# A change to a kernel

A Trainium2 kernel in raw Bass. Each change is traced through the code before it is run; then its result is given, and at the end why.

## The inputs

From the reference program:

~~~python
kernel_name = 'mk_conv_attn_hybrid_d4_conv_nhwc768_r4_7e69f8'
~~~

The reference program's inputs, by name, type and shape:

~~~text
x: float32 [8, 16, 16, 192]
L0_conv_qkv_w: float32 [192, 576]
L0_conv_qkv_b: float32 [576]
L0_conv_proj_w: float32 [192, 192]
L0_conv_proj_b: float32 [192]
L0_conv_rel_pos_h: float32 [27, 16]
L0_conv_rel_pos_w: float32 [27, 16]
L0_conv_norm1_w: float32 [192]
L0_conv_norm1_b: float32 [192]
L0_conv_norm2_w: float32 [192]
L0_conv_norm2_b: float32 [192]
L0_conv_fc1_w: float32 [192, 768]
L0_conv_fc1_b: float32 [768]
L0_conv_fc2_w: float32 [768, 192]
L0_conv_fc2_b: float32 [192]
L1_conv_w_qkv: float32 [192, 576]
L1_conv_b_qkv: float32 [576]
L1_conv_w_proj: float32 [192, 192]
L1_conv_b_proj: float32 [192]
L1_conv_rel_pos_h: float32 [63, 16]
L1_conv_rel_pos_w: float32 [63, 16]
L2_attn_W_kqv: float32 [192, 576]
L2_attn_b_kqv: float32 [576]
L2_attn_W_proj: float32 [192, 192]
L2_attn_b_proj: float32 [192]
L2_ffn_router_w: float32 [8, 192]
L2_ffn_w1: float32 [8, 512, 192]
L2_ffn_w2: float32 [8, 192, 512]
L3_attn_w_qkv: float32 [192, 576]
L3_attn_w_out: float32 [192, 192]
L3_attn_b_out: float32 [192]
L3_ffn_w_router: float32 [4, 192]
L3_ffn_gamma1: float32 [192]
L3_ffn_beta1: float32 [192]
L3_ffn_w1: float32 [1344, 192]
L3_ffn_b1: float32 [1344]
L3_ffn_w2: float32 [384, 960]
L3_ffn_b2: float32 [384]
~~~

## The kernel

This version passes the check below. Parts that the changes do not touch are left out, as marked.

~~~python
from contextlib import ExitStack
from itertools import chain
import numpy as np
import concourse.bass as bass
from concourse import mybir
F32 = mybir.dt.float32
BF16 = mybir.dt.bfloat16
ALU = mybir.AluOpType
ACT = mybir.ActivationFunctionType
AX = mybir.AxisListType
B, HH, WW, D = 8, 16, 16, 192
NTOK = HH * WW
HEADS, HD = 12, 16
QUADS, QH = 3, 4
IMGS = 2
TURNS = B // IMGS
T = IMGS * NTOK
TT = T // 128
CH = 96
WS = 14
NPAD = WS * WS
RR = 16
INNER = WS * WS
EDGE = NTOK - INNER
HALF0 = INNER // 2
EB = 2 * WS
MLP = 4 * D
NM = MLP // 128
# ... lines 29 to 35 left out
RING = 2
TURN_LAG, PV_LAG = 2, 3
P_RING = 3
VW = 2 * HD
WL = 2 * QUADS * 128 + D
class Attn:
    def __init__(self, name, scale, rel=0, pad=False, causal=False, act_keeps=False, pairs=False):
        self.name, self.scale, self.rel, self.pad, self.causal = name, scale, rel, pad, causal
        self.pairs = pairs
# ... lines 45 to 52 stand in the diff
PAIRS = 6
VALUE_LAG = 3
PAIR_STEPS = 10
class Signals:
    def __init__(self, nc, ctx, loop, names, per):
        self.sem = {n: ctx.enter_context(nc.semaphore(f"{loop}_{n}")) for n in names}
        self.per = {n: per.get(n, 1) for n in names}
        self.made = dict.fromkeys(names, 0)
class Port:
    def __init__(self, signals):
        self.s = signals
        self.seen = dict.fromkeys(signals.sem, 0)
        self.base = dict(self.seen)
        self.stage(0, 0)
        self.starting = True
    def stage(self, turn, coming=None, rounds=0, looping=False):
        self.turn, self.coming, self.rounds, self.looping = turn, coming, rounds, looping
        self.starting = False
        self.seen["dve_step"] = 0
    def next(self, name, n=1):
        self.seen[name] += n
        return self.s.sem[name], self.rounds * self.s.per[name] + self.seen[name]
    def passed(self, name, n):
        self.seen[name] += n
    def mark(self):
        self.base = dict(self.seen)
    def behind(self, name, n):
        return self.base[name] + n > self.seen[name]
    def to(self, name, n):
        return self.next(name, self.base[name] + n - self.seen[name])
    def ended(self, names, n):
        for name in names:
            self.seen[name] = self.base[name] + n
# ... lines 86 to 91 stand in the diff
NAMES = ["dve_step", "var_ready", "rstd_ready", "rows_ready", "turned", "xt0_ready", "xt1_ready", "q01_mm", "q2k0_mm",
         "k12_mm", "v_mm", "q01_ready", "q2k0_ready", "k12_ready", "v_ready", "rel_mm", "rel0_ready",
# ... lines 94 to 100 stand in the diff
        attend(i)
        while at < hops and at * steps < (i + 1) * hops:
            next(side, None)
            at += 1
    for _ in side:
        pass
# ... lines 107 to 111 left out
def round_a(q, run, jobs, more):
    a0, a1, a2, a3 = jobs
    run(q, L0, 1, a1(q, 0), 12)
    run(q, L1, 0, a1(q, 1), 12)
    run(q, L1, 1, a2(q, 0), 7)
    run(q, L2, 0, a2(q, 1), 7)
    if more:
        run(q, L2, 1, chain(a3(q, 0), a0(q, 0)), 11)
# ... lines 120 to 146 left out
    for hs, ws, at in parts:
# ... lines 148 to 155 left out
def program(nc, a, out, per):
    with ExitStack() as ctx:
        def sb(name, *shape, dt=F32):
            return ctx.enter_context(nc.sbuf_tensor(name, list(shape), dt))
        def sem(name):
            return ctx.enter_context(nc.semaphore(name))
        xall = sb("xall", 128, TURNS * TT, D)
        x = sb("x", 128, TT, D + 1)
        xn = sb("xn", 128, TT, D + 1)
        ou = sb("ou", 128, QUADS, NTOK)
        att = sb("att", 128, 2, D + 1)
        xt = sb("xt", CH + 1, 2, T)
        xp = sb("xp", CH + 1, 2, NTOK)
        qn = sb("qn", 128, QUADS, NTOK)
        qt = sb("qt", 128, IMGS, QUADS, NTOK)
        kz = sb("kz", 128, IMGS, 2, QUADS, NTOK)
        relt = sb("relt", 128, IMGS, QUADS, NTOK)
        ke = sb("ke", 128, IMGS, 2, QUADS, EDGE)
        negmax = sb("negmax", 128, P_RING, 2)
        v = sb("v", 128, IMGS, 3, HEADS, VW)
        ring = sb("ring", 128, 4 * 1024)
        p = ring[:, 0:P_RING * 512].rearrange("p (i k) -> p i k", i=P_RING)
# ... lines 178 to 183 stand in the diff
        mv = sb("mv", 128, TT, 2)
        ve = sb("ve", 128, 4)
        rstd = sb("rstd", 128, 4)
        nhalf = sb("nhalf", 128, 4)
        gsc = sb("gsc", CH + 1, 2)
# ... lines 189 to 204 left out
        gate = sb("gate", 128, IMGS, 2, E3)
        ones = sb("ones", 128, 128)
        order = sb("order", 128, E2)
        tri16 = sb("tri16", 128, 128, dt=BF16)
        ident16 = sb("ident16", 128, 128, dt=BF16)
        zone = sb("zone", 128, 4248)
        hid = zone[:, 0:NM * NTOK].rearrange("p (m t) -> p m t", m=NM)
        hids = [hid, relt[:, :, :, :].rearrange("p i s t -> p (i s) t")]
        z0 = NM * NTOK
        kpadz = zone[:, z0:z0 + 6 * NPAD].rearrange("p (c s k) -> p c s k", c=2, s=QUADS)
        hid2 = zone[:, 0:8 * T].rearrange("p (m t) -> p m t", m=8)
        lx = zone[:, z0:z0 + 772].rearrange("p (i d) -> p i d", i=TT)
        xg = zone[:, z0 + 772:z0 + 1544].rearrange("p (i d) -> p i d", i=TT)
# ... lines 218 to 224 stand in the diff
        moe2 = lw[:, 0:E2 * 4 * D].rearrange("p (e k n) -> p e k n", e=E2, k=4)
        rw = sb("rw", 128, 2 * E2 * I2)
# ... lines 227 to 237 stand in the diff
        ffn2a = rw[0:CH + 1, n3:n3 + 4 * D].rearrange("p (c f n) -> p c f n", c=2, f=2)
        cols = sb("cols", CH + 1, 2, 4)
        gb3 = sb("gb3", 128, 2, D)
        ident = sb("ident", 128, 128)
        par = sb("par", 128, 2, 2)
        vpad = sb("vpad", 98, HEADS, VW)
        winrow = sb("winrow", 128, EDGE)
# ... lines 245 to 247 left out
        rout = sb("rout", CH, 2, E2 + E3)
        ps = ctx.enter_context(nc.psum_tensor("ps", [128, 8, 512], F32))
        ld_x, ld_x_rest, ld_qkv, ld_rel, ld_rest, ld_b, ld_moe, ld_late, ld_ffn = (
            sem(n) for n in ("ld_x", "ld_x_rest", "ld_qkv", "ld_rel", "ld_rest", "ld_b", "ld_moe", "ld_late",
                          "ld_ffn"))
        set_up, const_ready, set_b, ffn2_summed = sem("set_up"), sem("const_ready"), sem("set_b"), sem("ffn2_summed")
        imp_in, imp_mm, imp_step, imp_done, stored = (sem("imp_in"), sem("imp_mm"), sem("imp_step"),
                                                      sem("imp_done"), sem("stored"))
        sa = Signals(nc, ctx, "a", NAMES, per.get("a", {}))
# ... lines 257 to 270 stand in the diff
        def turn_x(t):
            return xall[:, bass.ds(t * TT, TT), :]
        def image_x(t, im):
            return xall[:, bass.ds(t * TT + im * 2, 2), :]
        block = ctx.enter_context(nc.Block())
        @block.sync
        def _(sp):
            tokens = a["x"].rearrange("(t p) d -> p t d", p=128)
            sp.dma_start(xall[:, 0:TT, :], tokens[:, 0:TT, :]).then_inc(ld_x, 16)
            for dst, src in loads_qkv:
                sp.dma_start(dst, src).then_inc(ld_qkv, 16)
            for dst, src in loads_rel:
                sp.dma_start(dst, src).then_inc(ld_rel, 16)
# ... lines 284 to 296 stand in the diff
            with sp.Fori(0, TURNS) as t:
                sp.wait_ge(sbb.sem["turn_end"], (t + 1) * IMGS)
                sp.dma_start(out.rearrange("(t p) d -> p t d", p=128)[:, bass.ds(t * TT, TT), :],
                             turn_x(t)).then_inc(stored, 16)
            sp.wait_ge(stored, 16 * TURNS)
        @block.tensor
        def _(pe):
            def mm(o, w, m, start=True, stop=True):
                return pe.matmul(o, w, m, start=start, stop=stop)
            def turn_over(q, tiles):
                for c in range(2):
                    n = CH + c
                    at = 0
                    for z in tiles:
                        m = z.shape[0]
                        last = pe.transpose(ps[0:n, 6 + c, at:at + m], z[:, c * CH:c * CH + n], ident[0:m, 0:m])
                        at += m
# ... lines 314 to 319 left out
            def qkv(q, l, im):
# ... lines 321 to 357 left out
                if l.rel:
# ... lines 359 to 361 left out
                    for half in range(2):
# ... lines 363 to 365 left out
                        for k in range(8):
                            at = 8 * half + k
                            pe.matmul(oh_[:, :, k, :], rwt[:, 0, at % l.rel, :], qi[:, :, at, :],
                                      start=k == 0, stop=True, skip_group_check=True)
                        for k in range(8):
                            at = 8 * half + k
# ... lines 372 to 375 left out
            def attention(q, l, im):
# ... lines 377 to 381 left out
                def scores(i):
                    head, edge = l.tiles[i]
                    r, s, c = where(head)
                    if i >= RING:
                        if q.behind("exp_done", i - RING + 1):
                            pe.wait_ge(*q.to("exp_done", i - RING + 1))
                    bank = ps[:, i % RING, :]
# ... lines 389 to 396 left out
                    elif l.pad:
                        for half in range(2):
                            o = bank[0:HALF0, half * INNER:(half + 1) * INNER]
                            hs = slice(HALF0 * half, HALF0 * half + HALF0)
# ... lines 401 to 407 left out
                    else:
                        for half in range(2):
                            o = bank[:, half * NTOK:(half + 1) * NTOK]
                            hs = slice(128 * half, 128 * half + 128)
# ... lines 412 to 431 left out
                def turn_p(i):
                    if q.behind("exp_done", i + 1):
                        pe.wait_ge(*q.to("exp_done", i + 1))
                    if i >= 2:
                        if q.behind("pt_done", i - 1):
                            pe.wait_ge(*q.to("pt_done", i - 1))
# ... lines 438 to 443 left out
                def values(i):
                    head, edge = l.tiles[i]
                    if q.behind("pt_done", i + 1):
                        pe.wait_ge(*q.to("pt_done", i + 1))
# ... lines 448 to 450 left out
                    bank, t0 = (2, s * NTOK) if s < 2 else (5, 0)
                    todo = products(i)
                    for n_, (vv, c0, k, tok) in enumerate(todo):
                        last = mm(ps[32 * j:32 * j + 32, bank, t0 + tok:t0 + tok + k], vv,
                                  pt[0:vv.shape[0], i % PV_LAG, c0:c0 + k], n_ == 0, n_ == len(todo) - 1)
                    last.then_inc(*q.adds("pv_mm"))
                def step(i):
                    if i == 0:
                        if l.pad:
                            pe.wait_ge(const_ready, 1)
                            pe.wait_ge(*q.next("rel0_ready"))
                            pe.wait_ge(*q.next("rel1_ready"))
                            pe.wait_ge(*q.next("edge_ready"))
                        elif l.rel:
                            pe.wait_ge(*q.next("rel0_ready"))
                            pe.wait_ge(*q.next("rel1_ready"))
                        q.mark()
                    if i < n:
                        scores(i)
                    if TURN_LAG <= i < n + TURN_LAG:
                        turn_p(i - TURN_LAG)
# ... lines 472 to 481 stand in the diff
                            pe.wait_ge(*q.to("max_done", i))
                    if back is not None:
                        s2 = back // 2
                        if q.behind("shift_done", s2 + 1):
# ... lines 486 to 507 stand in the diff
                        pe.wait_ge(*q.to("max_done", 2 * s + 2))
                    for half in range(2):
                        last = pe.transpose(ps[:, 5, half * 128:half * 128 + 128], neg[:, s % 2, half, :], ident[:, :])
                    last.then_inc(*q.adds("neg_mm"))
                def values(s):
                    if q.behind("exp_done", 2 * s + 2):
# ... lines 514 to 525 stand in the diff
                    if front is not None or back is not None:
                        scores(front, back)
                    if i in (2, 4, 6):
                        shift(i // 2 - 1)
                    if i in (5, 7, 9):
                        values((i - 5) // 2)
                    if i == PAIR_STEPS - 1:
                        q.ended(("max_done", "exp_done"), PAIRS)
                        q.ended(("shift_done",), QUADS)
                return step
            def run(q, l, im, side, hops):
                if l.pairs:
                    slot(PAIR_STEPS, paired(q, l, im), side, hops)
                else:
                    slot(len(l.tiles) + PV_LAG, attention(q, l, im), side, hops)
# ... lines 541 to 551 left out
            def project(q, l, im):
                yield from turn_back(q)
                wait_xt(q)
                for i in range(2):
                    t0 = im * NTOK + i * 128
# ... lines 557 to 573 left out
            def gate_logits(q, w, im):
                n = w.shape[2]
                wait_xt(q)
                for i in range(2):
                    t0 = im * NTOK + i * 128
# ... lines 579 to 588 left out
            def side_a1(q, im):
# ... lines 590 to 605 left out
                mm(ps[0:CH, 6, NTOK:NTOK + 2], ggrp[:, :], gst[:, 0, :]).then_inc(*q.adds("stat_mm"))
                yield
                pe.wait_ge(*q.next("stat_ready"))
                mm(ps[0:CH, 6, NTOK + 2:NTOK + 4], ggrp[:, :], gst[:, 1, :]).then_inc(*q.adds("stat_mm"))
# ... lines 610 to 630 left out
            def side_b1(q, im):
# ... lines 632 to 638 left out
                for e in range(E3):
                    for half in range(2):
                        at = (e % 2) * NTOK + half * 128
# ... lines 642 to 663 left out
            def side_b2(q, im):
# ... lines 665 to 669 left out
                for i in range(2):
# ... lines 671 to 673 left out
                    for c in range(2):
                        t0 = im * NTOK + i * 128
# ... lines 676 to 690 left out
            mm(ps[:, 0, 0:E2], ones[:, :], imp[:, :]).then_inc(imp_mm, 1)
# ... lines 692 to 740 left out
            pe.wait_ge(ld_b, 16 * len(loads_b))
# ... lines 742 to 746 left out
            with pe.Fori(0, TURNS - 1) as t:
                q.stage(t, t + 1, t, True)
                round_b(q, run, jobs, True)
            q.stage(TURNS - 1, rounds=TURNS - 2)
            round_b(q, run, jobs, False)
        @block.scalar
        def _(act):
            def xt0(q, im, w=None):
                act.wait_ge(*q.next("turned", 1))
                q.passed("turned", 1)
                dst, src = xt[0:CH, 0, im * NTOK:(im + 1) * NTOK], ps[0:CH, 6, 0:NTOK]
                sc = {} if w is None else {"scale": cols[0:CH, 0, w:w + 1], "bias": cols[0:CH, 0, w + 1:w + 2]}
                f = ACT.Copy if w is None else ACT.Identity
                ins = act.activation(dst, src, f, **sc)
                if w == 0:
                    for z, pk in by_window(src, xp[0:CH, 0, :]):
                        ins = act.activation(pk, z, f, **sc)
                ins.then_inc(*q.adds("xt0_ready"))
# ... lines 765 to 771 stand in the diff
                act.wait_ge(*q.next("k12_mm"))
                if l.pairs:
                    ins = act.activation(kz[:, im, 0, 1:3, :].rearrange("p s t -> p (s t)"), ps[:, 6, :], ACT.Identity,
                                         scale=l.scale, bias=one16[:, 0:1])
                else:
                    for c in range(2):
                        ins = act.activation(kz[:, im, c, 1:3, :].rearrange("p s t -> p (s t)"), ps[:, 6, :],
# ... lines 779 to 781 left out
                if l.pad:
                    yield
                if l.rel:
                    for half in range(2):
                        act.wait_ge(*q.next("rel_mm"))
                        src = ps[0:64, 6 + half, 0:QUADS * 128].rearrange("p (s t) -> p s t", s=QUADS)
                        dst = relt[0:64, im, :, half * 128:(half + 1) * 128]
                        if l.pad:
                            n = 8 - 2 * half
                            src = src.rearrange("p s (h w) -> p s h w", h=8)[:, :, 0:n, 0:WS]
                            dst = relt[0:64, im, :, 8 * half * WS:(8 * half + n) * WS]
                            dst = dst.rearrange("p s (h w) -> p s h w", h=n)
                        ins = act.activation(dst, src, ACT.Copy)
                    ins.then_inc(*q.adds("rel0_ready"))
                    yield
            def attention(q, l):
                n = len(l.tiles)
                def keep_turned(i):
                    if q.behind("pt_mm", i + 1):
                        act.wait_ge(*q.to("pt_mm", i + 1))
                    if i >= PV_LAG:
                        if q.behind("pv_mm", i - PV_LAG + 1):
                            act.wait_ge(*q.to("pv_mm", i - PV_LAG + 1))
                    bank = ps[:, 3 + i % 2, :]
# ... lines 806 to 811 left out
                    ins.then_inc(*q.adds("pt_done"))
                def step(i):
# ... lines 814 to 817 left out
                    if i < n:
                        if q.behind("max_done", i + 1):
                            act.wait_ge(*q.to("max_done", i + 1))
# ... lines 821 to 823 left out
                        bank = ps[:, i % RING, :]
                        if l.tiles[i][1]:
                            parts = [(EDGE, 0, NTOK, 0)]
                        elif l.pad:
                            parts = [(HALF0, 0, INNER, 0), (HALF0, INNER, INNER, 1)]
                        elif l.causal:
# ... lines 830 to 832 left out
                        for m, at, k, c in parts:
                            ins = act.activation(p[0:m, i % P_RING, at:at + k], bank[0:m, at:at + k], ACT.Exp,
                                                 bias=negmax[0:m, i % P_RING, c:c + 1])
                        ins.then_inc(*q.adds("exp_done"))
                    if i == n + PV_LAG - 1:
                        act.wait_ge(*q.to("pv_mm", n))
                        quads01 = ps[:, 2, :].rearrange("p (s t) -> p s t", s=2)
                        quad2 = ps[:, 5, 0:NTOK].rearrange("p (s t) -> p s t", s=1)
                        for dst, src in ((ou[:, 0:2, :], quads01), (ou[:, 2:3, :], quad2)):
                            for z, pk in by_window(dst, src) if l.pad else [(dst, src)]:
                                ins = act.activation(z, pk, ACT.Copy)
# ... lines 844 to 850 stand in the diff
                    back = i - VALUE_LAG
                    if 0 <= back < PAIRS:
                        if q.behind("st_mm", back + 1):
                            act.wait_ge(*q.to("st_mm", back + 1))
# ... lines 855 to 873 stand in the diff
                for m in range(0, NM, 2):
                    act.wait_ge(*q.next("fc1_mm"))
                    act.activation(z[:, m:m + 2, :].rearrange("p m t -> p (m t)"), ps[:, 6 + m // 2 % 2, :],
                                   func).then_inc(*q.adds("h_ready"))
                yield
            def gate_exp(q, im):
                act.wait_ge(*q.next("gate_in"))
                act.activation(ge[:, 2 * im:2 * im + 2, :], gl[:, 2 * im:2 * im + 2, :], ACT.Exp)\
# ... lines 882 to 1033 left out
        def _(dve):
# ... lines 1035 to 1057 left out
            def xt1(q, im, w=None):
                dve.wait_ge(*q.next("turned", 2))
                dst, src = xt[:, 1, im * NTOK:(im + 1) * NTOK], ps[0:CH + 1, 7, 0:NTOK]
# ... lines 1061 to 1069 left out
            def divide(q):
                dve.wait_ge(*q.next("back_mm"))
                z = ps[:, 6:8, 0:QUADS * 128].rearrange("p i (h d) -> p i h d", h=HEADS)
                dve.reciprocal(rsum[:, :, :], z[:, :, :, HD]).then_inc(*q.adds("dve_step"))
# ... lines 1074 to 1077 left out
            def qkv(q, l, im):
# ... lines 1079 to 1102 left out
                if l.rel:
# ... lines 1104 to 1109 left out
                    c0, c1 = (ps[64:128, b, 0:QUADS * 128].rearrange("p (s h w) -> p s h w", s=QUADS, h=HH)
                              for b in (6, 7))
                    if not l.pad:
                        dst = relt[64:128, im, :, :].rearrange("p s (h w) -> p s h w", h=HH)
# ... lines 1114 to 1117 left out
                    else:
# ... lines 1119 to 1122 left out
                        def edge(r, z, hs, ws, below):
                            at, n, w = (INNER + EB, 2, WW) if below else (INNER, WS, 2)
                            dst = relt[r, im, :, at:at + n * w].rearrange("p s (h w) -> p s h w", h=n)[:, :, hs, ws]
# ... lines 1126 to 1132 left out
                        dve.wait_ge(*q.next("rel0_ready"))
                        r0, r1 = (ps[lo, b, 0:QUADS * 128].rearrange("p (s h w) -> p s h w", s=QUADS, h=8)
# ... lines 1135 to 1138 left out
                    ins.then_inc(*q.adds("rel1_ready"))
                    yield
            def attention(q, l):
                n = len(l.tiles)
                def row_max(i):
                    if q.behind("sc_mm", i + 1):
                        dve.wait_ge(*q.to("sc_mm", i + 1))
                    bank = ps[:, i % RING, :]
# ... lines 1147 to 1156 left out
                    ins.then_inc(*q.adds("max_done"))
                def keep_turned(i):
                    if q.behind("pt_mm", i + 1):
                        dve.wait_ge(*q.to("pt_mm", i + 1))
                    if i >= PV_LAG:
                        if q.behind("pv_mm", i - PV_LAG + 1):
                            dve.wait_ge(*q.to("pv_mm", i - PV_LAG + 1))
                    bank = ps[:, 3 + i % 2, :]
                    if l.tiles[i][1]:
                        dve.tensor_copy(pt[0:EDGE, i % PV_LAG, 0:EDGE], bank[0:EDGE, 0:EDGE])
                        ins = dve.tensor_copy(pt[0:98, i % PV_LAG, EDGE:3 * EDGE], bank[0:98, EDGE:3 * EDGE])
                    else:
                        m, k = (HALF0, 4 * HALF0) if l.pad else (128, NTOK + 128 if l.causal else T)
                        ins = dve.tensor_copy(pt[0:m, i % PV_LAG, 0:k], bank[0:m, 0:k])
                    ins.then_inc(*q.adds("pt_done"))
                def step(i):
                    if i == 0:
                        q.mark()
                    if i < n:
                        row_max(i)
                    if TURN_LAG <= i < n + TURN_LAG and not l.act_keeps:
                        keep_turned(i - TURN_LAG)
# ... lines 1179 to 1196 stand in the diff
                        q.mark()
                    if i < PAIRS:
                        row_max(i)
                    if i in (2, 4, 6):
# ... lines 1201 to 1211 stand in the diff
                dve.wait_ge(*q.next(name))
                dst = x[:, 2 * im:2 * im + 2, 0:D]
                return dve.tensor_tensor(dst, ps[:, 6, 0:2 * D].rearrange("p (i d) -> p i d", i=2), dst, ALU.add)
            def probabilities(q, n, im):
                i2 = slice(2 * im, 2 * im + 2)
                dve.wait_ge(*q.next("gate_mm"))
                lg = ps[:, 6, 0:2 * n].rearrange("p (i e) -> p i e", i=2)
                dve.tensor_reduce(gm[:, i2], lg, AX.X, ALU.max).then_inc(*q.adds("dve_step"))
                dve.wait_ge(*q.own("dve_step"))
                dve.tensor_tensor(gl[:, i2, 0:n], lg, gm[:, i2].unsqueeze(2).to_broadcast([128, 2, n]),
                                  ALU.subtract).then_inc(*q.adds("gate_in"))
                dve.wait_ge(*q.next("gate_exp"))
                dve.tensor_reduce(gs[:, i2], ge[:, i2, 0:n], AX.X, ALU.add).then_inc(*q.adds("dve_step"))
# ... lines 1225 to 1227 left out
                return gs[:, i2].unsqueeze(2).to_broadcast([128, 2, n])
# ... lines 1229 to 1237 left out
            def side_a1(q, im):
# ... lines 1239 to 1268 left out
                dve.tensor_tensor(gst[:, 1, :], gbi[0:CH, :], mv[0:CH, 0:2, 1], ALU.add).then_inc(*q.adds("stat_ready"))
                yield
                dve.wait_ge(*q.next("stat_mm"))
                dve.tensor_scalar(ve[0:CH, 0:2], gvar, 1e-5, None, ALU.add).then_inc(*q.adds("var_ready"))
# ... lines 1273 to 1278 left out
                dve.tensor_scalar(xt[:, 1, im * NTOK:(im + 1) * NTOK], ps[0:CH + 1, 7, 0:NTOK],
                                  gsc[:, 1:2], gbi[:, 1:2], ALU.mult, ALU.add).then_inc(*q.adds("xt1_ready"))
# ... lines 1281 to 1320 left out
            def side_b1(q, im):
# ... lines 1322 to 1356 left out
                dve.tensor_tensor(yb[:, i2, :], yb[:, i2, :], g3[:, 1], ALU.add).then_inc(*q.adds("dve_step"))
# ... lines 1358 to 1382 left out
            def side_b2(q, im):
                i2 = slice(2 * im, 2 * im + 2)
# ... lines 1385 to 1387 left out
                dve.tensor_tensor(x[:, i2, 0:D], x[:, i2, 0:D], lx[:, i2, 0:D], ALU.add).then_inc(*q.adds("dve_step"))
# ... lines 1389 to 1391 left out
                for e, (c0, c1) in enumerate(SEGS):
                    ins = dve.tensor_tensor(yb[:, i2, c0:c1],
                                            ps[:, 6, 0:2 * D].rearrange("p (i d) -> p i d", i=2)[:, :, c0:c1],
                                            gate[:, im, :, e:e + 1].to_broadcast([128, 2, c1 - c0]), ALU.mult)
                ins.then_inc(*q.adds("dve_step"))
                dve.wait_ge(*q.own("dve_step"))
                dve.tensor_tensor(image_x(q.turn, im), x[:, i2, 0:D], yb[:, i2, :], ALU.add)\
# ... lines 1399 to 1404 stand in the diff
            dve.memset(ones16[:, :], 1.0)
            for e in range(E2):
                dve.memset(order[:, e:e + 1], float(E2 - e))
            for z in (x, xn, att):
# ... lines 1409 to 1414 left out
            dve.memset(v[:, :, :, :, HD:VW], 1.0).then_inc(set_up, 1)
# ... lines 1416 to 1418 left out
            q = Port(sa)
# ... lines 1420 to 1422 left out
            with dve.Fori(0, TURNS - 1) as t:
                q.stage(t, t + 1, t, True)
                dve.sem_clear(q.s.sem["dve_step"])
                round_a(q, run, jobs, True)
            q.stage(TURNS - 1, rounds=TURNS - 2)
            dve.sem_clear(q.s.sem["dve_step"])
            round_a(q, run, jobs, False)
            dve.wait_ge(sa.sem["turn_end"], TURNS * IMGS)
# ... lines 1431 to 1436 left out
            dve.tensor_scalar(imp[:, :], rrun[:, :], 1.0, 0.01, ALU.add, ALU.add).then_inc(imp_step, 1)
# ... lines 1438 to 1444 left out
            def gates(q):
# ... lines 1446 to 1449 left out
                for k in range(2):
                    dve.tensor_reduce(gm[:, :], cw[:, :, :], AX.X, ALU.max).then_inc(*q.adds("dve_step"))
# ... lines 1452 to 1457 left out
                    dve.tensor_reduce(gm[:, :], oh[:, k], AX.X, ALU.max).then_inc(*q.adds("dve_step"))
# ... lines 1459 to 1466 left out
                dve.tensor_tensor(oh[:, 2], oh[:, 0], oh[:, 1], ALU.add).then_inc(*q.adds("dve_step"))
# ... lines 1468 to 1474 left out
                dve.tensor_reduce(gs[:, :], cw[:, :, :], AX.X, ALU.add).then_inc(*q.adds("dve_step"))
# ... lines 1476 to 1482 left out
            def experts(q, more):
# ... lines 1484 to 1486 left out
                for e in range(E2):
                    dve.wait_ge(*q.next("fc2_mm"))
                    for i in range(TT):
                        dst = x[:, i, 0:D]
# ... lines 1491 to 1502 left out
            q = Port(sm)
# ... lines 1504 to 1506 left out
            q.passed("acc_done", 2)
            q.passed("fc2_mm", 2)
            over(q)
            with dve.Fori(0, TURNS - 1) as t:
                q.stage(t, t + 1, t, True)
                dve.sem_clear(q.s.sem["dve_step"])
                experts(q, True)
            q.stage(TURNS - 1, rounds=TURNS - 2)
            dve.sem_clear(q.s.sem["dve_step"])
# ... lines 1516 to 1522 stand in the diff
            dve.wait_ge(ld_b, 16 * len(loads_b))
            q = Port(sbb)
            start_b(q, run, jobs)
            dve.wait_ge(ld_ffn, 16 * len(loads_ffn))
            dve.tensor_tensor(ffn2[:, :, 0, :], ffn2[:, :, 0, :], ffn2[:, :, 1, :], ALU.add)
            dve.tensor_tensor(ffn2a[:, :, 0, :], ffn2a[:, :, 0, :], ffn2a[:, :, 1, :], ALU.add)\
                .then_inc(ffn2_summed, 1)
            with dve.Fori(0, TURNS - 1) as t:
                q.stage(t, t + 1, t, True)
                dve.sem_clear(q.s.sem["dve_step"])
                round_b(q, run, jobs, True)
            q.stage(TURNS - 1, rounds=TURNS - 2)
            dve.sem_clear(q.s.sem["dve_step"])
            round_b(q, run, jobs, False)
        return {"a": sa.made, "m": sm.made, "b": sbb.made}
def attention_weights(w, b):
    o = np.zeros((CH + 1, 2, WL), np.float32)
    qk = o[:, :, 0:2 * QUADS * 128].reshape(CH + 1, 2, 2, HEADS, 32)
# ... lines 1541 to 1558 left out
        for axis, table in enumerate((rh, rw)):
            o[j, 0:HD, axis, :, j, 0:n] = table[idx].transpose(2, 0, 1)
    return o.reshape(128, -1)
def constants():
# ... lines 1563 to 1565 left out
    e1, e0 = np.zeros((2, 2, RR, NTOK), np.float32)
    e1[0, h, t] = e1[1, w, t] = 1
    e0[0, h % WS, t] = e0[1, w % WS, t] = 1
    edge = np.concatenate([t.reshape(HH, WW)[0:WS, WS:].ravel(), t[WS * WW:]])
    a, b = np.divmod(np.arange(NPAD), WS)
    ee = np.zeros((2, RR, EDGE + NPAD), np.float32)
    ee[:, :, 0:EDGE] = e0[:, :, edge]
    ee[0, a, EDGE + np.arange(NPAD)] = ee[1, b, EDGE + np.arange(NPAD)] = 1
    winrow = np.zeros((2, QH, RR, EDGE), np.float32)
    for n in range(4):
        row = n // 2, WS + n % 2
        real_h, real_w = (WS if n // 2 == 0 else HH - WS), (WS if n % 2 == 0 else WW - WS)
        ee[row][0:EDGE] = window[edge] != n
        ee[row][EDGE:] = (a < real_h) & (b < real_w)
        winrow[n // 2, :, WS + n % 2] = np.where(window[edge] == n, MASKED, 0)
    i = np.arange(128)
    c = np.arange(CH) // 6
    even = (i // 32 % 2 == 0).astype(np.float32)
    one16 = (i % 32 == HD).astype(np.float32).reshape(128, 1)
    par = np.stack([even, 1 - even], 1)
    par = np.stack([par * np.float32(L0.scale), par * np.float32(L3.scale)], 1).astype(np.float32)
# ... lines 1587 to 1593 stand in the diff
def by_head(z):
    o = np.zeros((2, QH, RR, QH, z.shape[2]), np.float32)
    for j in range(QH):
        o[:, j, :, j] = z
    return o.reshape(128, -1)
def kernel(**inputs):
    import concourse.bacc as bacc
    from concourse.bass_utils import run_bass_kernel_spmd as run
    i = {n: np.asarray(z) for n, z in inputs.items()}
    a = constants()
    a["x"] = i["x"].reshape(B * NTOK, D)
    l0 = attention_weights(i["L0_conv_qkv_w"], i["L0_conv_qkv_b"])
    l1 = attention_weights(i["L1_conv_w_qkv"], i["L1_conv_b_qkv"])
    perm = np.r_[D:2 * D, 0:D, 2 * D:3 * D]
    l2 = attention_weights(i["L2_attn_W_kqv"][:, perm], i["L2_attn_b_kqv"][perm])
    l3 = attention_weights(i["L3_attn_w_qkv"], None)
    a["wp"] = np.stack([by_chunk(i[w], i[b]) for w, b in (("L0_conv_proj_w", "L0_conv_proj_b"),
# ... lines 1611 to 1643 left out
    per = {}
    for _ in range(2):
        nc = bacc.Bacc("TRN2", target_bir_lowering=False, num_devices=1)
        aps = {n: nc.dram_tensor("in_" + n, z.shape, F32, kind="ExternalInput").ap() for n, z in a.items()}
        out = nc.dram_tensor("out", (B * NTOK, D), F32, kind="ExternalOutput").ap()
        per = program(nc, aps, out, per)
    r = run(nc, [{"in_" + n: z for n, z in a.items()}], core_ids=[0])
    return r.results[0]["out"].reshape(B, HH, WW, D)
~~~

## The check

Each version is built for the chip and then run in the instruction-level simulator with its race detector on. The run must end, and the outputs must be finite and agree with the reference within bounds. A version can fail by a data race, a semaphore race, a deadlock, NaN or inf, wrong values, a read of memory that it has not written, or a refusal by the build. The simulator fills memory that was never written with NaN and refuses most reads of bytes that still belong to an earlier tile. The race detector takes semaphore waits and drains, with what follows from them, as order. Queue order serves between TensorE's matmuls and transposes, except in the row-tile case below; on another engine it does not order a compute instruction's write after an earlier compute instruction's read, whatever the distance. It also counts as data races, when nothing orders them, two engines on one PSUM bank and 32-partition quadrant, reads included; two matmuls from different row tiles of one tiling mode into one bank and quadrant; and two Pool instructions in which different Q7 cores both read or both write the same 16 partitions, the cores being counted from each operand's start partition. A wait on an engine's compute instruction covers its earlier compute instructions. Most reads of SBUF or PSUM bytes last written under another tensor's name are refused, padding included.

## Change 1, to the kernel above

~~~diff
--- before.py
+++ after.py
@@ -45,8 +45,8 @@
         self.tiles = [(h, e) for h in range(HEADS) for e in range(2)] if pad else [(h, 0) for h in range(HEADS)]
         self.act_keeps = act_keeps
 L0 = Attn("l0", HD ** -0.5, rel=WS, pad=True)
-L1 = Attn("l1", HD ** -0.5, rel=HH)
-L2 = Attn("l2", HD ** -0.5, causal=True, act_keeps=True)
+L1 = Attn("l1", HD ** -0.5, rel=HH, pairs=True)
+L2 = Attn("l2", HD ** -0.5, causal=True, pairs=True)
 L3 = Attn("l3", D ** -0.5, pairs=True)
 L4 = Attn("l4", HD ** -0.5, pairs=True)
 LAYERS = L0, L1, L2, L3
@@ -86,6 +86,9 @@
     def adds(self, name):
         self.s.made[name] += self.looping
         return self.s.sem[name], 1
+    def lands(self, name):
+        self.s.made[name] += 16 * self.looping
+        return self.s.sem[name], 16
     def own(self, name):
         self.seen[name] += 1
         return self.s.sem[name], self.seen[name]
@@ -94,7 +97,7 @@
          "rel1_ready", "edge_ready", "sc_mm", "max_done", "exp_done", "pt_mm", "pt_done", "pv_mm", "at_ready",
          "back_mm", "div_done", "proj_mm", "fc1_mm", "h_ready", "fc2_mm", "acc_done", "stat_ready", "stat_mm",
          "gate_mm", "gate_in", "gate_exp", "choice_in", "choice_mm", "turn_end", "waited"]
-NAMES_B = NAMES + ["neg_mm", "shift_done", "st_mm"]
+NAMES += ["neg_mm", "shift_done", "st_mm", "strips_in"]
 def slot(steps, attend, side, hops):
     at = 0
     for i in range(steps):
@@ -178,6 +181,12 @@
         pt = ring[:, P_RING * 512:(P_RING + PV_LAG) * 512].rearrange("p (i k) -> p i k", i=PV_LAG)
         pk = ring[:, :].rearrange("p (i j k q) -> p i j k q", i=4, j=2, k=2)
         neg = sb("neg", 128, 2, 2, 128)
+        qm = sb("qm", 128, QUADS, NTOK)
+        early = sb("early", 128, 2 * MLP + NM * D + IMGS * QUADS * NTOK)
+        fc1 = early[0:CH + 1, 0:2 * MLP].rearrange("p (c n) -> p c n", c=2)
+        fc2 = early[:, 2 * MLP:2 * MLP + NM * D].rearrange("p (m n) -> p m n", m=NM)
+        strips = early[:, 2 * MLP + NM * D:].rearrange("p (i s t) -> p i s t", i=IMGS, s=QUADS)
+        lw2 = early[0:CH + 1, 0:4 * WL].rearrange("p (l c n) -> p l c n", l=2, c=2)
         one16 = sb("one16", 128, 1)
         pall = sb("pall", 128, TURNS * TT, E2)
         stats = sb("stats", 128, TT, 6)
@@ -218,7 +227,6 @@
         yb = zone[:, z0 + 1544:z0 + 2312].rearrange("p (i d) -> p i d", i=TT)
         lw = sb("lw", 128, max(3 * 2 * WL, E2 * 4 * D))
         wp = sb("wp", CH + 1, len(LAYERS), 2, D)
-        lw2 = sb("lw2", CH + 1, 2, 2, WL)
         wts = {n: lw[0:CH + 1, i * 2 * WL:(i + 1) * 2 * WL].rearrange("p (c n) -> p c n", c=2)
                for i, n in enumerate(("l0", "l1", "l2"))}
         wts |= {"l3": lw2[:, 0], "l4": lw2[:, 1]}
@@ -227,11 +235,10 @@
         n0, n1 = 2 * WS * QH * RR, 2 * HH * QH * RR
         relw = {"l0": rw[:, 0:n0].rearrange("p (a h n) -> p a h n", a=2, h=WS),
                 "l1": rw[:, n0:n0 + n1].rearrange("p (a h n) -> p a h n", a=2, h=HH)}
-        ez0, ez1, eze = (rw[:, n0 + n1 + i * QH * NTOK:n0 + n1 + (i + 1) * QH * NTOK]
-                         .rearrange("p (c k) -> p c k", c=QH) for i in range(3))
+        ez0, eze = (rw[:, n0 + n1 + i * QH * NTOK:n0 + n1 + (i + 1) * QH * NTOK]
+                    .rearrange("p (c k) -> p c k", c=QH) for i in range(2))
+        es1 = rw[:, n0 + n1 + 2 * QH * NTOK:n0 + n1 + 2 * QH * NTOK + NTOK]
         moe1 = rw[0:CH, :].rearrange("p (c e i) -> p c e i", c=2, e=E2)
-        fc1 = sb("fc1", CH + 1, 2, MLP)
-        fc2 = sb("fc2", 128, NM, D)
         n2, n3 = 2 * MLP, 2 * MLP + NM * 2 * D
         ffn1 = rw[0:CH + 1, 0:n2].rearrange("p (c n) -> p c n", c=2)
         ffn2 = rw[:, n2:n3].rearrange("p (m f n) -> p m f n", m=NM, f=2)
@@ -257,14 +264,14 @@
         sm = Signals(nc, ctx, "m", ["dve_step", "var_ready", "rstd_ready", "rows_ready", "turned", "xt0_ready",
                                     "xt1_ready", "fc1_mm", "h_ready", "fc2_mm", "acc_done", "turn_end", "waited"],
                      per.get("m", {}))
-        sbb = Signals(nc, ctx, "b", NAMES_B, per.get("b", {}))
+        sbb = Signals(nc, ctx, "b", NAMES, per.get("b", {}))
         loads_qkv = [(ident[:, :], a["ident"]), (cols[:, :, :], a["cols"]), (par[:, :, :], a["par"]),
                      (one16[:, :], a["one16"]), (wts["l0"], a["lw0"])]
         loads_rel = [(rw[:, 0:n0], a["relw0"]), (winrow[:, :], a["winrow"]), (ez0, a["ez0"]), (eze, a["eze"]),
                      (kpadz, a["kpadz"]), (vpad[:, :, :], a["vpad"]), (tri[:, :], a["tri"])]
         loads_rest = [(fc1[:, :, :], a["fc1"]), (fc2[:, :, :], a["fc2"]), (fc2b[:, :], a["fc2b"]),
                       (ggrp[:, :], a["ggrp"]), (wts["l1"], a["lw1"]), (rw[:, n0:n0 + n1], a["relw1"]),
-                      (ez1, a["ez1"]), (wts["l2"], a["lw2"]), (rout[:, :, :], a["rout"]),
+                      (es1, a["es1"]), (wts["l2"], a["lw2"]), (rout[:, :, :], a["rout"]),
                       (wp[:, :, :, :], a["wp"])]
         loads_b = [(lw2[:, :, :, :], a["lwb"]), (gb3[:, :, :], a["gb3"]), (ties[:, :, :], a["ties"])]
         loads_ffn = [(ffn1, a["ffn1"]), (ffn2, a["ffn2"]), (ffn2a, a["ffn2a"])]
@@ -284,13 +291,32 @@
             for dst, src in loads_rest:
                 sp.dma_start(dst, src).then_inc(ld_rest, 16)
             sp.dma_start(xall[:, TT:, :], tokens[:, TT:, :]).then_inc(ld_x_rest, 16)
-            for dst, src in loads_b:
-                sp.dma_start(dst, src).then_inc(ld_b, 16)
+            def stripes(q):
+                for im in range(IMGS):
+                    sp.wait_ge(*q.next("rel0_ready"))
+                    sp.wait_ge(*q.next("rel1_ready"))
+                    for j in range(QH):
+                        for axis in range(2):
+                            sp.dma_start(strips[32 * j + RR * axis:32 * j + RR * (axis + 1), im, :, :],
+                                         relt[64 * axis + RR * j:64 * axis + RR * (j + 1), im, :, :])\
+                                .then_inc(*q.lands("strips_in"))
+                q.passed("rel0_ready", IMGS)
+                q.passed("rel1_ready", IMGS)
+            q = Port(sa)
+            q.passed("rel0_ready", IMGS)
+            q.passed("rel1_ready", IMGS)
+            with sp.Fori(0, TURNS - 1) as t:
+                q.stage(t, t + 1, t, True)
+                stripes(q)
+            q.stage(TURNS - 1, rounds=TURNS - 2)
+            stripes(q)
             sp.wait_ge(sa.sem["proj_mm"], (TURNS - 1) * 3 * IMGS + 2 * IMGS)
             sp.dma_start(moe1, a["moe1"]).then_inc(ld_moe, 16)
             sp.dma_start(moe2[:, 0:EARLY], a["moe2"][:, 0:EARLY]).then_inc(ld_moe, 16)
             sp.wait_ge(sa.sem["proj_mm"], TURNS * 3 * IMGS)
             sp.dma_start(moe2[:, EARLY:], a["moe2"][:, EARLY:]).then_inc(ld_late, 16)
+            for dst, src in loads_b:
+                sp.dma_start(dst, src).then_inc(ld_b, 16)
             sp.wait_ge(sm.sem["turn_end"], TURNS)
             for dst, src in loads_ffn:
                 sp.dma_start(dst, src).then_inc(ld_ffn, 16)
@@ -472,10 +498,20 @@
                     if PV_LAG <= i:
                         values(i - PV_LAG)
                     if i == n + PV_LAG - 1:
-                        q.ended(("exp_done", "pt_done"), n)
+                        q.ended(("exp_done", "pt_done", "max_done"), n)
                 return step
             def paired(q, l, im):
-                qm = qn
+                def masks(i, back):
+                    wide = [128, 2, 128]
+                    for j in range(2):
+                        if i is not None:
+                            pe.matmul(ps[:, j, :].rearrange("p (f k) -> p f k", f=2)[:, :, 0:128], ident16[:, :],
+                                      tri16[:, :].unsqueeze(1).to_broadcast(wide), start=True, stop=False,
+                                      skip_group_check=True)
+                        if back is not None:
+                            pe.matmul(ps[:, 2 + j, :].rearrange("p (f k) -> p f k", f=2)[:, :, 0:128], tri16[:, :],
+                                      ident16[:, :].unsqueeze(1).to_broadcast(wide), start=True, stop=False,
+                                      skip_group_check=True)
                 def scores(i, back):
                     if i is not None:
                         if i and q.behind("max_done", i):
@@ -486,22 +522,42 @@
                             pe.wait_ge(*q.to("shift_done", s2 + 1))
                         if back and q.behind("exp_done", back):
                             pe.wait_ge(*q.to("exp_done", back))
-                    for half in range(2):
+                    if l.causal:
+                        masks(i, back)
+                    todo = [(half, part) for half in range(2) for part in range(2 if l.rel else 1)]
+                    for half, part in todo:
                         hs = slice(half * 128, half * 128 + 128)
                         cs = slice(half * NTOK, (half + 1) * NTOK)
+                        first, end = part == 0, part == 1 or not l.rel
                         if i is not None:
                             for j in range(2):
                                 r0 = 32 * (2 * (i % 2) + j)
-                                r = slice(r0, r0 + HD)
-                                last = mm(ps[:, j, cs], qt[r, im, i // 2, hs], kz[r, im, 0, i // 2, :])
-                            if half:
+                                r, rr = slice(r0, r0 + HD), slice(r0, r0 + 32)
+                                if l.causal:
+                                    ks = slice(0, 128 + 128 * half)
+                                    last = pe.matmul(ps[:, j, half * 128:half * 256 + 128], qt[r, im, i // 2, hs],
+                                                     kz[r, im, 0, i // 2, ks], start=False, stop=True,
+                                                     skip_group_check=True)
+                                elif part:
+                                    last = mm(ps[:, j, cs], strips[rr, im, i // 2, hs], es1[rr, :], False, True)
+                                else:
+                                    last = mm(ps[:, j, cs], qt[r, im, i // 2, hs], kz[r, im, 0, i // 2, :], True, end)
+                            if (half, part) == todo[-1]:
                                 last.then_inc(*q.adds("sc_mm"))
                         if back is not None:
                             for j in range(2):
                                 r0 = 32 * (2 * (back % 2) + j)
-                                r = slice(r0, r0 + HD + 1)
-                                last = mm(ps[:, 2 + j, cs], kz[r, im, 0, s2, hs], qm[r, s2, :])
-                            if half:
+                                r, rr = slice(r0, r0 + HD + 1), slice(r0, r0 + 32)
+                                if l.causal:
+                                    qs = slice(half * 128, NTOK)
+                                    last = pe.matmul(ps[:, 2 + j, half * NTOK:NTOK + half * 128],
+                                                     kz[r, im, 0, s2, hs], qm[r, s2, qs], start=False, stop=True,
+                                                     skip_group_check=True)
+                                elif part:
+                                    last = mm(ps[:, 2 + j, cs], es1[rr, hs], strips[rr, im, s2, :], False, True)
+                                else:
+                                    last = mm(ps[:, 2 + j, cs], kz[r, im, 0, s2, hs], qm[r, s2, :], True, end)
+                            if (half, part) == todo[-1]:
                                 last.then_inc(*q.adds("st_mm"))
                 def shift(s):
                     if q.behind("max_done", 2 * s + 2):
@@ -514,12 +570,15 @@
                         pe.wait_ge(*q.to("exp_done", 2 * s + 2))
                     bank, t0 = (4, s * NTOK) if s < 2 else (5, NTOK)
                     for k in range(2):
+                        c0 = 128 * k if l.causal else 0
                         for j in range(QH):
-                            last = mm(ps[32 * j:32 * j + 32, bank, t0:t0 + NTOK], v[:, im, k, s * QH + j, :],
-                                      pk[:, (2 * s + j // 2) % 4, j % 2, k, :], k == 0, k == 1)
+                            last = mm(ps[32 * j:32 * j + 32, bank, t0 + c0:t0 + NTOK], v[:, im, k, s * QH + j, :],
+                                      pk[:, (2 * s + j // 2) % 4, j % 2, k, 0:NTOK - c0], k == 0, k == 1)
                     last.then_inc(*q.adds("pv_mm"))
                 def step(i):
                     if i == 0:
+                        if l.rel:
+                            pe.wait_ge(*q.next("strips_in", 16 * 2 * QH))
                         q.mark()
                     front, back = i if i < PAIRS else None, i - VALUE_LAG
                     back = back if 0 <= back < PAIRS else None
@@ -765,7 +824,7 @@
             def qkv(q, l, im):
                 sc = 1 if l is L3 else 0
                 act.wait_ge(*q.next("q01_mm"))
-                dst = qn[:, :, :] if l.pad else qt[:, im]
+                dst = qn if l.pad else qt[:, im]
                 act.activation(dst[:, 0:2, :].rearrange("p s t -> p (s t)"), ps[:, 6, :], ACT.Copy)\
                     .then_inc(*q.adds("q01_ready"))
                 yield
@@ -844,7 +903,8 @@
                         ins.then_inc(*q.adds("at_ready"))
                         q.ended(("max_done", "pt_mm", "pv_mm"), n)
                 return step
-            def paired(q):
+            def paired(q, l):
+                k = NTOK + 128 if l.causal else T
                 def step(i):
                     if i == 0:
                         q.mark()
@@ -855,19 +915,18 @@
                         if back >= 4:
                             if q.behind("pv_mm", (back - 4) // 2 + 1):
                                 act.wait_ge(*q.to("pv_mm", (back - 4) // 2 + 1))
-                        act.activation(pk[:, back % 4].rearrange("p j k q -> p (j k q)"),
-                                       ps[:, 2:4, :].rearrange("p b k -> p (b k)"), ACT.Exp)\
-                            .then_inc(*q.adds("exp_done"))
+                        act.activation(pk[:, back % 4].rearrange("p j k q -> p j (k q)")[:, :, 0:k],
+                                       ps[:, 2:4, 0:k], ACT.Exp).then_inc(*q.adds("exp_done"))
                     if i == PAIR_STEPS - 1:
                         act.wait_ge(*q.to("pv_mm", QUADS))
                         act.activation(ou[:, 0:2, :].rearrange("p s t -> p (s t)"), ps[:, 4, :], ACT.Copy)
                         act.activation(ou[:, 2, :], ps[:, 5, NTOK:T], ACT.Copy).then_inc(*q.adds("at_ready"))
-                        q.ended(("st_mm",), PAIRS)
+                        q.ended(("st_mm", "max_done"), PAIRS)
                         q.ended(("pv_mm",), QUADS)
                 return step
             def run(q, l, im, side, hops):
                 if l.pairs:
-                    slot(PAIR_STEPS, paired(q), side, hops)
+                    slot(PAIR_STEPS, paired(q, l), side, hops)
                 else:
                     slot(len(l.tiles) + PV_LAG, attention(q, l), side, hops)
             def hidden(q, z, func):
@@ -1179,18 +1238,23 @@
                     if i == n + PV_LAG - 1:
                         q.ended(("sc_mm", "pt_mm", "pv_mm"), n)
                 return step
-            def paired(q, im):
+            def paired(q, l, im):
                 def row_max(i):
                     if q.behind("sc_mm", i + 1):
                         dve.wait_ge(*q.to("sc_mm", i + 1))
                     s = i // 2
                     at = neg[:, s % 2].rearrange("p f (j c) -> p j f c", j=QH)[:, 2 * (i % 2):2 * (i % 2) + 2, :, HD]
-                    dve.tensor_reduce(at, ps[:, 0:2, :].rearrange("p j (f k) -> p j f k", f=2), AX.X, ALU.max,
-                                      negate=True).then_inc(*q.adds("max_done"))
+                    if l.causal:
+                        dve.tensor_reduce(at[:, :, 0], ps[:, 0:2, 0:128], AX.X, ALU.max, negate=True)
+                        dve.tensor_reduce(at[:, :, 1], ps[:, 0:2, 128:384], AX.X, ALU.max, negate=True)\
+                            .then_inc(*q.adds("max_done"))
+                    else:
+                        dve.tensor_reduce(at, ps[:, 0:2, :].rearrange("p j (f k) -> p j f k", f=2), AX.X, ALU.max,
+                                          negate=True).then_inc(*q.adds("max_done"))
                 def shift(s):
                     if q.behind("neg_mm", s + 1):
                         dve.wait_ge(*q.to("neg_mm", s + 1))
-                    dve.tensor_tensor(qn[:, s, :], ps[:, 5, 0:NTOK], qt[:, im, s, :], ALU.add)\
+                    dve.tensor_tensor(qm[:, s, :], ps[:, 5, 0:NTOK], qt[:, im, s, :], ALU.add)\
                         .then_inc(*q.adds("shift_done"))
                 def step(i):
                     if i == 0:
@@ -1201,11 +1265,11 @@
                         shift(i // 2 - 1)
                     if i == PAIR_STEPS - 1:
                         q.ended(("sc_mm",), PAIRS)
-                        q.ended(("neg_mm",), QUADS)
+                        q.ended(("neg_mm", "pv_mm"), QUADS)
                 return step
             def run(q, l, im, side, hops):
                 if l.pairs:
-                    slot(PAIR_STEPS, paired(q, im), side, hops)
+                    slot(PAIR_STEPS, paired(q, l, im), side, hops)
                 else:
                     slot(len(l.tiles) + PV_LAG, attention(q, l), side, hops)
             def residual(q, name, im):
@@ -1399,6 +1463,7 @@
                     .then_inc(*q.adds("turn_end"))
                 dve.wait_ge(*q.next("turn_end"))
                 yield
+            dve.memset(neg[:, :, :, :], 0.0)
             dve.memset(nhalf[:, :], -0.5)
             dve.memset(ve[:, :], 1.0)
             dve.memset(ones[:, :], 1.0)
@@ -1516,7 +1581,6 @@
             experts(q, False)
             for z in (lx, xg):
                 dve.memset(z[:, :, D:D + 1], 1.0)
-            dve.memset(neg[:, :, :, :], 0.0)
             dve.memset(gl[:, :, :], 0.0).then_inc(set_b, 1)
             dve.wait_ge(set_b, 1)
             jobs = side_b0, side_b1, side_b2
@@ -1587,7 +1651,8 @@
     all_ones = np.ones((128, 128))
     ties = np.stack([np.hstack([i[:, None] < i[None, :], all_ones]),
                      np.hstack([all_ones, i[:, None] > i[None, :]])], 1).astype(np.float32)
-    return {"ez0": by_head(e0), "ez1": by_head(e1), "eze": by_head(ee), "winrow": winrow.reshape(128, EDGE),
+    return {"ez0": by_head(e0), "es1": np.tile(e1.reshape(2 * RR, NTOK), (QH, 1)), "eze": by_head(ee),
+            "winrow": winrow.reshape(128, EDGE),
             "par": par, "one16": one16, "ties": ties, "tri": np.where(i[None, :] > i[:, None], MASKED, 0).astype(np.float32),
             "ident": np.eye(128, dtype=np.float32),
             "ggrp": np.where(c[:, None] == c[None, :], 1 / 6, 0).astype(np.float32)}
~~~

### Trace

1. The diff, in order.
 - `L1` and `L2` become `pairs=True`.
 - `lands` adds 16 per DMA; `strips_in`, `neg_mm`, `shift_done`, `st_mm` join NAMES.
 - New `qm`, and `early`, which holds fc1, fc2, strips and the later lw2.
 - `ez1` becomes `es1` (256 columns); `eze` moves.
 - SP gains `stripes`, and `loads_b` moves later.
 - PE `paired` gains masks, rel parts and the `strips_in` wait; PE attention ends `max_done`.
 - ACT exp is narrowed for causal; its `ended` gains `max_done`.
 - DVE: causal row max, `qm`, `pv_mm` ended, `neg` memset moved to the start.
 - `constants` builds es1.

2. Layout of `early`. WL = 2·3·128+192 = 960. fc1 is 0:1536, fc2 1536:2688, strips 2688:4224, lw2 0:3840. So lw2 overlays fc1, fc2, all of strips image 0 and half of image 1. SP loads lw2 after `sp.wait_ge(sa.sem["proj_mm"], TURNS * 3 * IMGS)`, the 24th projection, which follows every L1 score on PE. The strips DMAs themselves are ordered through PE's `strips_in` wait. Space shrinks: lw2's 15 KiB goes, qm (3 KiB) and strips (6 KiB) come. The line that uses fc1 last is not printed, so nothing is held against it.

3. Values of strips. `relt` has partition 64·axis+16j+r; the copy puts it at 32j+16·axis+r. es1 tiles (2·16,256) four times, the same order. Head pair i uses `r0 = 32*(2*(i%2)+j)`, s = i//2. For i=0 rows 0 and 32, i=3 rows 64 and 96 of s=1, i=5 rows 64 and 96 of s=2. Correct.

4. Can PE's wait on `strips_in` be met by image 1's DMAs? Image 0 waits 128 = 8 DMAs × 16. Image 1's DMAs need its rel copies, which need `rel_mm` from `a1(q,1)`. `slot` calls `attend(0)` before that side, so PE has passed 128 first. The next wait is 256. The Trainium skill on DMA says only the full increment means landed, and each wait takes the full count. Closed.

5. SP's rel counts. Two are passed for the starting L0; each turn it waits 3 and 4, then passes 2 for the next L0. With four increments per turn, t=1 asks 7 and 8, t=2 asks 11 and 12, the final stage 8+7=15 and 16. These match L0, L0, L1, L1 per turn.

6. Causal arithmetic. Masks start columns 0:128 and 256:384. Score half 0 writes 0:128, half 1 writes 128:384, whose diagonal block is 256:384. Columns 128:256 had their bits cleared by the mask's start, so they are overwritten, as the skill's PSUM page states. The transposed side writes 0:256 and 256:384; `tri16` as the stationary operand gives the transposed mask. Exp covers 384 columns; values k=1 takes 128 of them into output columns 128:256. Row maxima read 0:128 and 128:384. Right.

7. Banks at handover. L0 to L1: PE has waited all `exp_done` and `pt_done` in L0. Bank 2 is rewritten at pair step 3; the side starts with project's `turn_back` in step 0, and ACT's `at_ready` presumably gates it, though that line is not printed. Row tiles: j=0,1 use different banks, and moving from i to i+1 has `max_done` or `exp_done` between. ACT waits `pv_mm` 3 before leaving pk. DVE and ACT bases: sc_mm 6, neg_mm 3, pv_mm 3, max_done 6, st_mm 6. These agree with the increments made.

8. `neg` is zeroed at the start by DVE, before any row max; a transpose reads it after `max_done`, which covers the memset. `qm` is written before `shift_done`; its rewrite waits `neg_mm`, issued after the earlier readers on PE. Closed.

9. PE's own rel counts. Formerly L1's attention took `elif l.rel: pe.wait_ge(*q.next("rel0_ready"))` and the same for rel1. L1 now goes to `paired`, where step 0 has only `q.next("strips_in", 16 * 2 * QH)`. No `passed` for rel0 or rel1 is added on PE, though SP has one. Do ACT and DVE still increment for L1? Yes: both are under `if l.rel:` in qkv, so 4 per turn.

10. Run it. Start: L0 image 0 waits 1. Loop t=0: L0 image 1 waits 2. L1's increments make 3 and 4. L0 image 0 of turn 1 is increment 5, but PE asks `seen` = 3. In the loop that is 4t+3 against the needed 4t+5. Last stage: L0 image 1 asks 8+4=12, where 14 is needed. Each of these waits was already met by L1's increments, so neither holds PE for the new `relt`.

11. Does another wait close it? Step 0 also has `q.next("edge_ready")`, which only L0 consumes and stays exact. Its producer is not printed. If that engine itself waited both rel signals, the order follows; if it only builds `ke`, it does not. PE's last wait on ACT in L2 image 1 is exp_done 6, from ACT step 8. `a0(q,0)` is the tail of an 11-hop side over 10 steps, so ACT's `relt` copy can lie after it. PE's `rel_mm` precedes that copy and gives no order back. Nothing printed orders L0's first `relt` read after the new copy.

12. Weighing. Buffers, masks, DMA counts and handovers hold. The two dropped counts remain: PE's L0 waits from turn 1 on are two increments too low, so relt reads by PE and writes by ACT or DVE are unordered unless `edge_ready` covers them. The forecast is a data race on `relt`; the alternative is a pass through `edge_ready`.

Verdict before the run: it fails with a data race (chance of passing: 35 in 100).

### Result

The version failed with a data race.

~~~text
RaceCondition: Single-core race (core 0)
READ(relt) without proper synchronization with prior op WRITE(relt) which is DVE instruction #369, but this READ is only synchronized with DVE instructions through #368.
Prior Instruction I-8859 : DVE TensorCopy wait:S[a_rel_mm]>=R[DVE_tmp_8850] out=[dt.float32@relt_set+98304:[[1536, 64], [256, 3], [14, 14], [1, 8]]] in=[dt.float32@ps_set+265216:[[4096, 64], [128, 3], [1, 112]]] 
Current Instruction I-2169 :  PE Matmult out=[dt.float32@ps_set:[[4096, 98], [1, 196]]] in=[dt.float32@rw_set+3840:[[8192, 128], [16, 14], [1, 14]], dt.float32@relt_set:[[1536, 128], [1, 98]]] start_tensor_calc=False stop_tensor_calc=True tile_size=(128, 128) tile_position=(0, 0) 
~~~

## Trying a fix

Steps 9 and 10 found it. DVE #369 (I-8859) is L0's copy into `relt` for a later turn; PE's read I-2169 is L0's score matmul, covered only through #368. The missing L1 counts leave the `rel0_ready` and `rel1_ready` waits two too low, and `edge_ready` does not cover the gap.

~~~diff
--- before.py
+++ after.py
@@ -580,4 +580,6 @@
                         if l.rel:
                             pe.wait_ge(*q.next("strips_in", 16 * 2 * QH))
+                            q.passed("rel0_ready", 1)
+                            q.passed("rel1_ready", 1)
                         q.mark()
                     front, back = i if i < PAIRS else None, i - VALUE_LAG
~~~

Each L1 image now moves PE's two counts by one, so the next L0 asks 4t+5, and its second image in the last stage asks 14. The `strips_in` wait already follows both rel signals through SP, so no wait is lost. No wait or space is added; the higher targets equal increments made before the read. What remains is a fault the race hid, perhaps in the last use of fc1 or at a bank handover, whose lines are not all printed. Chance of passing: 76 in 100.

The patched version passed the check.

The run confirms the counts: with both `passed` lines the race is gone, and the rest of the change runs clean under the check; the patched version was not run on a chip. The patch cures the fault. It adds no wait instruction, raises the targets of the waits that were too low to the counts they need, and keeps every part of the change. The fault the forecast feared behind the race did not show. The printed code shows no other place to mend.

## Why change 1 failed

The deciding rule comes from the code's `Port.next`: the wait's target is the engine's own running count, so that count must match the increment the wait is meant for; here PE had to wait for or pass each of L1's rel increments. Before the change, `attention` waited for both signals in step 0 for L1 as well, which kept PE's count exact. A chip is exposed too: the Trainium skill says engines run in parallel and synchronise only through semaphores, so PE may read old relative terms.

The trace in hindsight. The pass forecast for the patched version came true, and so did the failure forecast for the change. Steps 9 and 10 decided it. Recounted for the failing version, the last turn's L0 asks 11 for image 0, in the loop's last round, and 12 for image 1, in the last stage, where 13 and 14 are needed; this agrees with step 10's 12 against 14.

Step 12 overstates the reach: inside the loop L0 image 1 asks 4t+2, which is exact, so of the waits from turn 1 on only those of image 0, and that of image 1 in the last stage, are two too low. Step 11 rested on the unprinted producer of `edge_ready`; the message settles that it did not order the reported write before the read. Its argument about the ACT copy is not the reported pair, which is a DVE write. Step 7 also leaned on an unprinted line, about `at_ready`; the patched version's pass supports that handover under the check only. The `strips_in`, mask and `early` doubts likewise raised no fault there.

To carry over. When a layer moves to a new code path while its producers still increment a shared semaphore, check on every consuming engine that each increment is still waited for or passed, and compute the next turn's wait value.
